# A change to a kernel

A Trainium2 kernel in raw Bass. Each change is traced through the code before it is run; then its result is given, and at the end why.

## The inputs

From the reference program:

~~~python
kernel_name = 'mk_xattn_ffn_d2_seqx_r8_3e7f0e'
~~~

The reference program's inputs, by name, type and shape:

~~~text
x: float32 [16, 128, 256]
ctx_2048: float32 [16, 128, 256]
L0_xattn_ssm_kernel: float32 [16, 256]
L0_xattn_D: float32 [16]
L0_ffn_gate_weight: float32 [16, 256]
L0_ffn_e_score_correction_bias: float32 [16]
L0_ffn_gate_w: float32 [16, 128, 256]
L0_ffn_up_w: float32 [16, 128, 256]
L0_ffn_down_w: float32 [16, 256, 128]
L0_ffn_sh_gate_w: float32 [256, 256]
L0_ffn_sh_up_w: float32 [256, 256]
L0_ffn_sh_down_w: float32 [256, 256]
L1_ffn_Wg: float32 [8, 256]
L1_ffn_W1: float32 [896, 256]
L1_ffn_W2: float32 [256, 896]
L1_ffn_W3: float32 [896, 256]
L1_ffn_A1: float32 [8, 32, 256]
L1_ffn_B1: float32 [8, 896, 32]
L1_ffn_A2: float32 [8, 32, 896]
L1_ffn_B2: float32 [8, 256, 32]
L1_ffn_A3: float32 [8, 32, 256]
L1_ffn_B3: float32 [8, 896, 32]
~~~

## The kernel

This version passes the check below. Parts that the changes do not touch are left out, as marked.

~~~python
import concourse.bass as bass
from concourse import mybir
from contextlib import ExitStack
FP32 = mybir.dt.float32
F32R = mybir.dt.float32r
BF16 = mybir.dt.bfloat16
FP16 = mybir.dt.float16
INT32 = mybir.dt.int32
ALU = mybir.AluOpType
ACT = mybir.ActivationFunctionType
AX = mybir.AxisListType
P = 128
BATCH = 16
SEQ = 128
DIM = 256
TOKENS = BATCH * SEQ
TILES = TOKENS // P
HALVES = DIM // P
# ... lines 19 to 58 left out
LORA_BLOCKS = 7
LORA_CHUNKS = LORA_BLOCKS + 1
LORA_COLS = 6 * DIM
def build(nc, a, out):
    x_rows = a["x"].rearrange("(t p) d -> p t d", p=P)
    out_rows = out.rearrange("(t p) d -> p t d", p=P)
# ... lines 65 to 67 left out
    with ExitStack() as whole:
        psum = whole.enter_context(nc.psum_tensor("psum", [P, 8, 512], FP32))
# ... lines 70 to 72 left out
        with ExitStack() as residual:
# ... lines 74 to 78 left out
            x_sb = keep("x_sb", [P, TILES, DIM])
            bias_sb, comb_idx = keep("bias_sb", [P, EXPERTS]), keep("comb_idx", [P, TILES, TOP_EXPERTS], INT32)
            with ExitStack() as layer:
# ... lines 82 to 84 left out
                with ExitStack() as memory:
                    x_parts = first_phase(nc, memory, a, x_rows, kpad_dram, y_dram, ident, x_sb, bias_sb, norm, *w, psum, banks)
                ctx_ring = far("ctx_ring", [P, CTX_SLOTS, 2 * DIM], FP32)
                with ExitStack() as memory:
                    stage = moe_phase(nc, memory, a, y_dram, slots_dram, ident, x_sb, bias_sb, comb_idx, *x_parts, *w, ctx_ring, banks)
            w = [keep(n, [P, LORA_CHUNKS, LORA_COLS], F32R) for n in ("lora_w_hi", "lora_w_lo")]
            with ExitStack() as memory:
                tail_phase(nc, memory, a, stage, slots_dram, out_rows, ident, x_sb, comb_idx, norm, *w, ctx_ring, banks)
# ... lines 93 to 111 left out
def first_phase(nc, memory, a, x_rows, kpad_dram, y_dram, ident, x_sb, bias_sb, norm, w_hi, w_lo, psum, banks):
# ... lines 113 to 132 left out
    with ExitStack() as s:
# ... lines 134 to 162 left out
        def _(sp):
            def load_x(i):
                sp.dma_start(x_sb[:, 4 * i:4 * i + 4, :], x_rows[:, 4 * i:4 * i + 4, :]).then_inc(x_loaded[i], 16)
# ... lines 166 to 200 left out
        def _(pool):
            def find_rstd(tiles, step, n):
                nc.gpsimd.tensor_scalar_add(rstd[:, tiles], meanvar[:, tiles, 1], EPS).then_inc(step, 1)
                nc.gpsimd.tensor_scalar_mul(shift[:, tiles], meanvar[:, tiles, 0], -1.0)
                pool.wait_ge(step, n + 1)
                nc.gpsimd.tensor_tensor(rstd[:, tiles], rstd[:, tiles], minus_half[:, tiles], ALU.pow)\
                  .then_inc(step, 1)
                pool.wait_ge(step, n + 2)
                nc.gpsimd.tensor_tensor(shift[:, tiles], shift[:, tiles], rstd[:, tiles], ALU.mult).then_inc(step, 1)
# ... lines 210 to 215 left out
            def weights_low(k):
                pool.wait_ge(hi_split, 2 * k + 2)
                nc.gpsimd.dma_start(w_lo[:, W_ORDER[k], :], a["moe_weights"][W_ORDER[k]], accum_op=ALU.add)\
                  .then_inc(lo_split if k else first_low, 16)
            def x_low(e):
                pool.wait_ge(hi_done, e + 1)
                nc.gpsimd.tensor_tensor(token_cols(x_lo, 2 * P * e, 2 * P), x_t[:, e % X_SLOTS, :, :],
                                        token_cols(x_hi, 2 * P * e, 2 * P).bitcast(FP32), ALU.subtract).then_inc(lo_done, 1)
# ... lines 224 to 232 left out
            for n, (h, c) in enumerate(CONV_ORDER):
# ... lines 234 to 247 left out
                for first, rows, columns in (((0, low, low), (OWN, feat, high)) if distinct(n) else ((0, feat, feat),)):
                    shape = [P, HALVES * CHUNK_B, rows.shape[-1], columns.shape[-1]]
                    last = nc.gpsimd.tensor_tensor(
                        kv[:, n % KV_SLOTS, :, first:first + shape[2] * shape[3]].rearrange(
                            "p n (i j) -> p n i j", j=shape[3]),
                        rows.unsqueeze(3).broadcast_to(shape), columns.unsqueeze(2).broadcast_to(shape), ALU.mult)
# ... lines 254 to 258 left out
        def _(act):
            def normalize(tiles, pair, done):
                for k, t in enumerate(tiles):
                    last = nc.scalar.activation(y[:, pair % Y_PAIRS, k, :], x_sb[:, t, :], ACT.Identity,
# ... lines 263 to 268 left out
            def query_copy(p):
                act.wait_ge(q_transposed, p + 1)
                nc.scalar.copy(token_cols(q_t, 2 * P * p, 2 * P),
                               q_banks[p % 4][:, :].rearrange("p (c t) -> p c t", c=HALVES)).then_inc(q_copied, 1)
            def weights_high(k):
                act.wait_ge(staged[k % STAGES], 16 * (k // STAGES + 1))
                nc.scalar.copy(w_hi[:, W_ORDER[k], :], stage[:, k % STAGES, :]).then_inc(hi_split, 1)
# ... lines 276 to 283 left out
            def x_columns(e):
# ... lines 285 to 288 left out
                nc.scalar.copy(x_t[:, e % X_SLOTS, :, :], turn_bank[:, :].rearrange("p (c t) -> p c t", c=HALVES))\
                  .then_inc(xt_copied, 1)
            def x_high(e):
                act.wait_ge(xt_copied, e + 1)
                nc.scalar.copy(token_cols(x_hi, 2 * P * e, 2 * P), x_t[:, e % X_SLOTS, :, :]).then_inc(hi_done, 1)
# ... lines 294 to 419 left out
        def _(dve):
            def query_stats(i):
                dve.wait_ge(x_loaded[i], 16)
                for t in range(4 * i, 4 * i + 4):
                    nc.vector.bn_stats(stats[:, t, :], x_sb[:, t, :]).then_inc(q_stats, 1)
# ... lines 425 to 428 left out
            def query_rows(p):
# ... lines 430 to 432 left out
                for k in range(2):
                    t = 2 * p + k
                    last = nc.vector.tensor_scalar(y[:, p % Y_PAIRS, k, :], x_sb[:, t, :], meanvar[:, t, 0:1],
                                                   rstd[:, t:t + 1], ALU.subtract, ALU.mult)
                last.then_inc(q_ready, 1)
            def add_attention(e):
                tiles = slice(2 * e, 2 * e + 2)
                dve.wait_ge(att_turned, e + 1)
                nc.vector.tensor_tensor(x_sb[:, tiles, :], x_sb[:, tiles, :],
                                        back_bank(e)[:, :].rearrange("p (t d) -> p t d", t=2),
                                        ALU.add).then_inc(x_added, 1)
            def end_stats(e):
                dve.wait_ge(x_added, e + 1)
                for t in (2 * e, 2 * e + 1):
                    last = nc.vector.bn_stats(stats[:, t, :], x_sb[:, t, :])
# ... lines 448 to 453 left out
            def x_parts(e):
# ... lines 455 to 458 left out
                nc.vector.tensor_tensor(lo, x, hi.bitcast(FP32), ALU.subtract).then_inc(lo_done, 1)
            dve.wait_ge(k_loaded, 32)
            nc.vector.tensor_tensor(kpad[:, P - 1:P], kpad[:, P - 1:P], d_col[:, :], ALU.add).then_inc(d_added, 1)
# ... lines 462 to 466 left out
            for n, (h, c) in enumerate(CONV_ORDER):
# ... lines 468 to 484 left out
                for j, i, y_ji in parts:
                    shape = [P, width, j.stop - j.start, i.stop - i.start]
                    last = nc.vector.tensor_tensor(prod[:, :, j, i], y_ji,
                                                   query[:, :, i].unsqueeze(2).broadcast_to(shape), ALU.mult)
# ... lines 489 to 516 left out
def pick_first_max(dve_step, nc, values, shape, order, scratch):
# ... lines 518 to 521 left out
    dve_step(nc.vector.tensor_tensor(hit, hit, order, ALU.mult))
    dve_step(nc.vector.reduce_max(top_hit, hit, axis=AX.X))
    dve_step(nc.vector.tensor_tensor(hit, hit, top_hit_wide, ALU.is_equal))
    dve_step(nc.vector.scalar_tensor_tensor(values, hit, -BIG, values, ALU.mult, ALU.add))
    return hit
def moe_phase(nc, memory, a, y_dram, slots_dram, ident, x_sb, bias_sb, comb_idx, x_hi, x_lo, w_hi, w_lo, ctx_ring,
# ... lines 528 to 570 left out
    with ExitStack() as s:
        def sem(name):
            return s.enter_context(nc.semaphore(name))
        order_done, sigmoid_done, step, picked_ready, weights_ready, weights_stored = map(sem, (
            "order_done", "sigmoid_done", "step", "picked_ready", "weights_ready", "weights_stored"))
        gu_done, silu_done, prod_done, hi_done, down_done, out_copied = map(sem, (
            "gu_done", "silu_done", "prod_done", "hi_done", "down_done", "out_copied"))
# ... lines 578 to 637 left out
        def _(pe):
            def shared_gate_up(m):
                if m >= 2:
                    pe.wait_ge(prod_done, m - 1)
                shared_products(nc, banks, w_hi, w_lo, x_hi, x_lo, m, (0, 1)).then_inc(gu_done, 1)
            def shared_down(m):
# ... lines 644 to 646 left out
                pe.wait_ge(prod_done, m + 1)
# ... lines 648 to 694 left out
            def turn_rows(q):
# ... lines 696 to 698 left out
                else:
                    pe.wait_ge(prod_done, SHARED_STEPS)
# ... lines 701 to 705 left out
            def gate_up(q):
# ... lines 707 to 709 left out
                if q >= 2:
                    pe.wait_ge(prod_done, of_pairs(q - 1))
# ... lines 712 to 720 left out
            def turn_hidden(q):
                pe.wait_ge(prod_done, of_pairs(q + 1))
# ... lines 723 to 756 left out
        def _(act_eng):
# ... lines 758 to 761 left out
            def shared_rows(g):
# ... lines 763 to 765 left out
                for o in range(2):
                    nc.scalar.copy(shared_out[:, g % 2, 2 * o:2 * o + 2, :],
# ... lines 768 to 786 left out
            def hidden_high(q):
# ... lines 788 to 790 left out
                nc.scalar.copy(ht_hi[:, q % 2, :], ht_banks[q % 2][:, 0:DIM]).then_inc(ht_high, 1)
            def rows_high(q):
# ... lines 793 to 800 left out
                nc.scalar.copy(xt_hi[:, q % XT_SLOTS, :], turn_banks[q % 2][:, :]).then_inc(hi_done, 1)
            def y_copy(q):
# ... lines 803 to 805 left out
                nc.scalar.copy(y_out[:, q % Y_SLOTS, :], y_banks[q % 2][:, :]).then_inc(y_copied, 1)
            def gate_silu(q):
                act_eng.wait_ge(gu_done, of_pairs(q + 1) - SHARED_EARLY)
                if q >= 2:
                    act_eng.wait_ge(prod_done, of_pairs(q - 1))
# ... lines 811 to 823 left out
        def _(pool):
            def add_rows(g):
                pool.wait_ge(out_copied, 2 * (g + 1))
                nc.gpsimd.dma_start(x_sb[:, 4 * g:4 * g + 4, :], shared_out[:, g % 2, :, :], accum_op=ALU.add)\
# ... lines 828 to 847 left out
            for k in range(LOWS_EARLY, FBLOCKS):
                nc.gpsimd.dma_start(w_lo[:, W_ORDER[k], :], a["moe_weights"][W_ORDER[k]], accum_op=ALU.add)\
# ... lines 850 to 865 left out
        def _(dve):
            steps = [0]
            def dve_step(ins):
                steps[0] += 1
                ins.then_inc(step, 1)
                dve.wait_ge(step, steps[0])
# ... lines 872 to 874 left out
            def group_scores():
                dve.wait_ge(sigmoid_done, 1)
                dve_step(nc.vector.tensor_tensor(choice[:, :, 0:E], scores[:, :, :],
                                                 bias_sb[:, :].unsqueeze(1).broadcast_to([P, T, E]), ALU.add))
                for half in range(2):
                    pairs = [choice[:, :, 0:E].rearrange("p t (g q r) -> p t g q r", g=G, r=2)[:, :, :, half, r]
                             for r in range(2)]
                    into = [v[:, :, half].rearrange("p (t g) -> p t g", g=G) for v in (pair_hi, pair_lo)]
# ... lines 883 to 889 left out
                dve_step(nc.vector.tensor_tensor(flat_score, flat_top, flat_second, ALU.add))
            def pick_group(n):
# ... lines 892 to 896 left out
                else:
                    dve_step(nc.vector.tensor_tensor(g_mask[:, :, :], g_mask[:, :, :], hit, ALU.add))
            def drop_groups():
                dve_step(nc.vector.tensor_scalar(g_pen[:, :, :], g_mask[:, :, :], BIG, -BIG, ALU.mult, ALU.add))
                for per_group, op in ((g_mask, ALU.mult), (g_pen, ALU.add)):
# ... lines 902 to 916 left out
            def expert_weights():
                dve_step(nc.vector.scalar_tensor_tensor(weights[:, :, :], rest[:, :, 0:E], -2 * BIG, scores[:, :, :],
                                                        ALU.is_lt, ALU.mult))
# ... lines 920 to 923 left out
                nc.vector.tensor_tensor(weights[:, :, :], weights[:, :, :],
                                        w_sum[:, :].unsqueeze(2).broadcast_to(wide_e), ALU.mult)\
                  .then_inc(weights_ready, 1)
            def shared_product(m):
# ... lines 928 to 930 left out
                nc.vector.tensor_tensor(act[:, m % 2, :], silu[:, m % 2, :], up_banks[m % 2][:, :],
                                        ALU.mult).then_inc(prod_done, 1)
            def tile_ranges():
# ... lines 934 to 939 left out
                dve_step(nc.vector.tensor_tensor(per_expert[:, :, :], upto[:, :, :],
                                                 tiles_of[:, :].unsqueeze(1).broadcast_to(square), ALU.mult))
                dve_step(nc.vector.reduce_sum(tile_end[:, :], per_expert[:, :, :], axis=AX.X))
                dve_step(nc.vector.tensor_tensor(tile_start[:, :], tile_end[:, :], tiles_of[:, :], ALU.subtract))
            def best_slots():
                ranks = rank_bank[:, 0:T * E].rearrange("p (t e) -> p t e", e=E)
                dve_step(nc.vector.scalar_tensor_tensor(
                    slot[:, :, :], tile_start[:, :].unsqueeze(1).broadcast_to(wide_e), float(P), ranks,
                    ALU.mult, ALU.add))
                dve_step(nc.vector.scalar_tensor_tensor(slot[:, :, :], slot[:, :, :], 1.0, picked[:, :, :],
                                                        ALU.add, ALU.mult))
# ... lines 951 to 953 left out
            def tiles_and_lanes():
                dve_step(nc.vector.tensor_scalar(tile_at[:, :, :], slot_best[:, :, :], 1.0 / P,
                                                 -(1.0 / P) - 0.49609375, ALU.mult, ALU.add))
                dve_step(nc.vector.tensor_scalar_add(tile_at[:, :, :], tile_at[:, :, :], ROUNDING))
                dve_step(nc.vector.tensor_scalar_add(tile_of[:, :, :], tile_at[:, :, :], -ROUNDING))
                dve_step(nc.vector.scalar_tensor_tensor(lane_of[:, :, :], tile_of[:, :, :], -float(P),
                                                        slot_best[:, :, :], ALU.mult, ALU.add))
# ... lines 961 to 1017 left out
            def hidden_low(q):
# ... lines 1019 to 1021 left out
                nc.vector.tensor_tensor(ht_lo[:, q % 2, :], ht_banks[q % 2][:, 0:DIM],
                                        ht_hi[:, q % 2, :].bitcast(FP32), ALU.subtract).then_inc(ht_low, 1)
            def weight_products(q):
                dve.wait_ge(gathered[q % (ROW_SLOTS // 2)], 32 * (2 * q // ROW_SLOTS + 1))
                slot0 = 2 * q % ROW_SLOTS
                nc.vector.tensor_tensor(row_w[:, q % 2, :, :], rows_in[:, slot0:slot0 + 2, DIM:ROW],
                                        is_expert[:, 2 * q:2 * q + 2, :], ALU.mult).then_inc(w_mul, 1)
# ... lines 1029 to 1031 left out
            def rows_low(q):
# ... lines 1033 to 1035 left out
                nc.vector.tensor_tensor(xt_lo[:, q % XT_SLOTS, :], turn_banks[q % 2][:, :],
                                        xt_hi[:, q % XT_SLOTS, :].bitcast(FP32), ALU.subtract).then_inc(xt_low, 1)
            def hidden(q):
# ... lines 1039 to 1042 left out
                for k in range(2):
                    cols = slice(k * P, (k + 1) * P)
                    last = nc.vector.scalar_tensor_tensor(
                        h[:, q % 2, cols], sl[:, q % 2, cols], slot_w[:, q % XT_SLOTS, k:k + 1],
                        gu_banks[q % 2][:, k * DIM + P:(k + 1) * DIM], ALU.mult, ALU.mult)
                last.then_inc(prod_done, 1)
# ... lines 1049 to 1067 left out
TG = 2
GT = TG * P
NG = TILES // TG
FB = LORA_BLOCKS
LAST_CHUNK = NG * FB
FIRST_STEP, END_STEP = -FB, LAST_CHUNK + 4
# ... lines 1074 to 1083 left out
def attention_group(S):
    group = S // FB + 1
    return group if 0 <= group < NG else None
def tail_phase(nc, memory, a, stage, slots_dram, out_rows, ident, x_sb, comb_idx, norm, w_hi, w_lo, ctx_ring, banks):
# ... lines 1088 to 1092 left out
    am_hi, am_lo = (sb(n, [P, PICKS, 2, 2 * GT], F32R) for n in ("am_hi", "am_lo"))
# ... lines 1094 to 1099 left out
    x_t = sb("lora_x_t", [P, HALVES, GT])
    x_hi, x_lo = (sb(n, [P, 2, HALVES, GT], F32R) for n in ("lora_x_hi", "lora_x_lo"))
# ... lines 1102 to 1110 left out
    masks_sb = sb("masks_sb", [P, 2, PICKS, 2 * GT], BF16)
    ratio_sb = sb("ratio_sb", [P, 2, GT])
    mix = sb("mix", [P, 2, 2 * GT])
    f = sb("hid", [P, 2, PICKS, GT])
    hid_hi, hid_lo = (sb(n, [P, 2, 2, GT], F32R) for n in ("hid_hi", "hid_lo"))
    t_hi, t_lo = (sb(n, [P, HALVES, GT], F32R) for n in ("t_hi", "t_lo"))
    x_banks, out_banks, term_banks, att_banks = ([banks[b] for b in group] for group in (
        X_BANKS, OUT_BANKS, TERM_BANKS, ATT_BANKS))
    with ExitStack() as s:
# ... lines 1120 to 1125 left out
        hi_split, lo_split, gate_loaded, padding_done, ident_cast, stored = map(sem, (
            "lora_hi_split", "lora_lo_split", "gate_loaded", "padding_done", "ident_cast", "stored"))
# ... lines 1128 to 1133 left out
        logits_done, gap_ready, step, masks_ready, ratio_ready, masks_spread, ratio_spread = map(
            sem, ("logits_done", "gap_ready", "step", "masks_ready", "ratio_ready", "masks_spread",
                  "ratio_spread"))
        masks_copied, ratio_copied, first_w_done = map(sem, ("masks_copied", "ratio_copied", "first_w_done"))
        a_done, am_mul, am_hi_done, am_lo_dve, am_lo_pool = map(sem, (
            "a_done", "am_mul", "am_hi_done", "am_lo_dve", "am_lo_pool"))
        first_done, second_done, silu_done, prod_done, weighted, both_done, hi_done, lo_done, down_done = map(sem, (
            "first_done", "second_done", "silu_done", "prod_done", "weighted", "both_done", "hi_done", "lo_done",
            "down_done"))
        terms_done = sem("terms_done")
        t_mul, t_sum, t_hi_done, t_lo_done, out_done, out_added = map(sem, (
            "t_mul", "t_sum", "t_hi_done", "t_lo_done", "out_done", "out_added"))
        block = s.enter_context(nc.Block())
        def is_chunk(F):
            return 0 <= F < LAST_CHUNK
        def adds_through(t):
            return TOP_EXPERTS * min(t + 1, TG) + 3 * max(t + 1 - TG, 0)
        @block.sync
        def _(sp):
            def load_weights(k):
                sp.wait_ge(lo_split, k - STAGE_SLOTS + 1)
                sp.dma_start(stage[:, k % STAGE_SLOTS, :], lora_unit(a, k)).then_inc(staged[k % STAGE_SLOTS], 16)
            def load_context(b):
# ... lines 1157 to 1164 stand in the diff
                sp.wait_ge(gathered[t], 16)
            for k in range(STAGE_SLOTS, 2 * STAGE_SLOTS):
                load_weights(k)
            for S in range(FIRST_STEP, END_STEP):
                g, n = S // FB, S % FB
                for k in low_units(S):
                    if k + STAGE_SLOTS < W_UNITS:
                        load_weights(k + STAGE_SLOTS)
                if n == 1 and attention_group(S) is not None:
                    for t in (TG * (g + 1), TG * (g + 1) + 1):
                        if t + CTX_SLOTS < T:
# ... lines 1176 to 1182 stand in the diff
                cols = slice(which * DIM + c * P, which * DIM + (c + 1) * P)
                return w_hi[:, chunk, cols], w_lo[:, chunk, cols]
            def base(F):
                g, n = F // FB, F % FB
                if n == 0:
                    pe.wait_ge(x_low, g + 1)
                if g == 0:
                    pe.wait_ge(lo_split, 2 * (n + 2))
                if F >= 2:
                    pe.wait_ge(prod_done, 2 * (F - 1))
                for w in range(2):
                    for c in range(HALVES):
                        x = x_hi[:, g % 2, c, :], x_lo[:, g % 2, c, :]
                        for k, (wp, xp) in enumerate(split_products(weight_cols(n, w, c), x)):
                            nc.tensor.matmul(x_banks[F % 2][:, w * GT:(w + 1) * GT], wp, xp,
                                             start=(w == 0 and c == 0 and k == 0), stop=False, skip_group_check=True)
            def low_rank(F, kind):
                g, n = F // FB, F % FB
                if n == 0:
                    pe.wait_ge(am_lo_pool, 2 * g + kind + 1)
                    pe.wait_ge(am_lo_dve, 2 * g + kind + 1)
                if kind == 1:
                    pe.wait_ge(prod_done, 2 * F + 1)
                for w in range(2):
                    for half in range(HALVES):
                        cols = slice(half * GT, (half + 1) * GT)
                        am = am_hi[:, kind, w, cols], am_lo[:, kind, w, cols]
                        for k, (wp, ap) in enumerate(split_products(weight_cols(n, 2 + w, half), am)):
                            last = nc.tensor.matmul(x_banks[F % 2][:, w * GT:(w + 1) * GT], wp, ap, start=False,
                                                    stop=(half == 1 and k == 2), skip_group_check=True)
                last.then_inc(second_done if kind else first_done, 1)
            def low_rank_in(g):
# ... lines 1215 to 1217 left out
                    pe.wait_ge(lo_split, 2)
                else:
                    pe.wait_ge(masks_copied, 2 * (g + 1))
                for w in range(2):
                    for half in range(HALVES):
                        for c in range(HALVES):
                            cols = slice(w * 2 * DIM + c * DIM + half * P, w * 2 * DIM + c * DIM + (half + 1) * P)
                            w_parts = w_hi[:, FB, cols], w_lo[:, FB, cols]
                            x = x_hi[:, g % 2, c, :], x_lo[:, g % 2, c, :]
                            for k, (wp, xp) in enumerate(split_products(w_parts, x)):
                                last = nc.tensor.matmul(a_banks[w][:, half * GT:(half + 1) * GT], wp, xp,
                                                        start=(c == 0 and k == 0), stop=(c == HALVES - 1 and k == 2))
                    last.then_inc(a_done, 1)
            def terms(F):
                g, n = F // FB, F % FB
                pe.wait_ge(lo_done, 2 * F + 2)
                if F == 0:
                    pe.wait_ge(am_mul, 4)
                hid = [v[:, F % 2, :, :].rearrange("p w t -> p (w t)") for v in (hid_hi, hid_lo)]
                for half in range(HALVES):
                    if n == 0 and g >= 1:
                        pe.wait_ge(t_mul, HALVES * (g - 1) + half + 1)
# ... lines 1240 to 1246 stand in the diff
                    pe.wait_ge(ratio_copied, g + 1)
                for t in range(TG):
                    rows = slice(t * P, (t + 1) * P)
                    w = w_hi[:, n, 4 * DIM:5 * DIM], w_lo[:, n, 4 * DIM:5 * DIM]
                    for k, (hp, wp) in enumerate(split_products(
                            (hid_hi[:, F % 2, BOTH, rows], hid_lo[:, F % 2, BOTH, rows]), w)):
                        last = nc.tensor.matmul(out_banks[g % 2][:, t * DIM:(t + 1) * DIM], hp, wp,
                                                start=(n == 0 and t == 0 and k == 0), stop=False,
                                                skip_group_check=True)
# ... lines 1256 to 1269 stand in the diff
                    pe.wait_ge(am_mul, 4 * G)
                for k in range(TG):
                    b = TG * G + k
                    if b >= CTX_SLOTS:
                        pe.wait_ge(ctx_loaded[b % CTX_SLOTS], 32 * (b // CTX_SLOTS))
                    pe.wait_ge(y_ready, b + 1)
                    for m in range(HALVES):
                        last = nc.tensor.matmul(att_banks[k][:, m * DIM:(m + 1) * DIM],
                                                ctx_ring[:, b % CTX_SLOTS, m * P:(m + 1) * P], y[:, k, :],
                                                start=True, stop=True)
                    last.then_inc(scores_done, 1)
            def attention_out(G):
                for k in range(TG):
                    pe.wait_ge(exp_done, HALVES * (TG * G + k + 1))
                    pe.wait_ge(scaled_done, HALVES * (TG * G + k + 1))
                    for m in range(HALVES):
                        last = nc.tensor.matmul(att_banks[0][:, k * DIM:(k + 1) * DIM], scaled[:, k, m * P:(m + 1) * P],
                                                weights[:, k, m, :], start=(m == 0), stop=(m == HALVES - 1))
                last.then_inc(att_done, 1)
            def turn(G):
                pe.wait_ge(z_ready, G + 1)
                for c in range(HALVES):
                    for k in range(TG):
                        last = nc.tensor.transpose(att_banks[1][:, c * GT + k * P:c * GT + (k + 1) * P],
# ... lines 1294 to 1304 left out
            def spread_picks(G):
                if G == 0:
                    pe.wait_ge(ident_cast, 1)
                for kind in range(PICKS):
                    pe.wait_ge(masks_ready, PICKS * G + kind + 1)
                    for half in range(HALVES):
                        for k in range(TG):
                            picked = masks[:, kind, k, half * 4:(half + 1) * 4, :].rearrange("p e r -> p (e r)")
                            cols = slice(half * GT + k * P, half * GT + (k + 1) * P)
# ... lines 1314 to 1317 left out
                if G >= 2:
                    pe.wait_ge(out_added, TG * (G - 1))
# ... lines 1320 to 1323 left out
            for S in range(FIRST_STEP, END_STEP):
                g, n = S // FB, S % FB
                G = attention_group(S)
                if is_chunk(S) and S >= EARLY_BASE:
                    base(S)
                if is_chunk(S - 1):
                    low_rank(S - 1, 1)
                if is_chunk(S):
# ... lines 1332 to 1334 left out
                if is_chunk(S - 2):
                    terms(S - 2)
                    down(S - 2)
                if n == 2 and 1 <= g <= NG:
# ... lines 1339 to 1344 left out
                    if n == 2:
                        turn(G)
                    if n == 3:
                        logits(G)
                    if n == 3 and G == 0:
                        low_rank_in(0)
                        base(0)
                    if n == 5:
                        spread_picks(G)
                    if n == 5 and G == 0:
                        base(1)
        @block.scalar
        def _(act):
            def high_weights(k):
                if k >= STAGE_SLOTS:
                    act.wait_ge(staged[k % STAGE_SLOTS], 16 * (k // STAGE_SLOTS))
                nc.scalar.copy(w_hi[:, W_CHUNK[k // 2], (k % 2) * W_COLS:(k % 2 + 1) * W_COLS],
                               stage[:, k % STAGE_SLOTS, :]).then_inc(hi_split, 1)
            def silu(F, k):
                act.wait_ge(second_done if k else first_done, F + 1)
                if F >= 2:
                    act.wait_ge(lo_done, 2 * (F - 1))
                nc.scalar.activation(f[:, F % 2, k, :], x_banks[F % 2][:, 0:GT], ACT.Silu).then_inc(silu_done, 1)
# ... lines 1368 to 1374 stand in the diff
                    act.wait_ge(down_done, F - 1)
                nc.scalar.copy(hid_hi[:, F % 2, BOTH, :], f[:, F % 2, 0, :]).then_inc(hi_done, 1)
            def inputs_high(g, u):
                kind, w = u // 2, u % 2
                act.wait_ge(am_mul, 4 * g + u + 1)
                if g >= 1:
# ... lines 1381 to 1390 stand in the diff
                    act.wait_ge(top_done, b + 1)
                    if G >= 1:
                        act.wait_ge(att_done, G)
                    for m in range(HALVES):
                        nc.scalar.activation(weights[:, k, m, :], att_banks[k][:, m * DIM:(m + 1) * DIM], ACT.Exp,
                                             bias=minus_top[:, b, m:m + 1],
                                             accum_out=total[:, b, m:m + 1]).then_inc(exp_done, 1)
            def turned_copies(G):
                act.wait_ge(turned, G + 1)
                if G >= 1:
                    act.wait_ge(logits_done, G)
                    act.wait_ge(x_low, G)
                nc.scalar.copy(x_t[:, :, :], att_banks[1][:, :].rearrange("p (c t) -> p c t", c=HALVES))\
                  .then_inc(xt_copied, 1)
                act.wait_ge(xt_copied, G + 1)
                if G >= 2:
                    act.wait_ge(second_done, FB * (G - 1))
                nc.scalar.copy(x_hi[:, G % 2, :, :], x_t[:, :, :]).then_inc(x_hi_done, 1)
            def picks_copies(G):
                for kind in range(PICKS):
                    act.wait_ge(masks_spread, PICKS * G + kind + 1)
                    if G >= 2:
                        act.wait_ge(t_mul, HALVES * (G - 1))
                    nc.scalar.copy(masks_sb[:, G % 2, kind, :], att_banks[kind][:, :]).then_inc(masks_copied, 1)
                act.wait_ge(ratio_spread, G + 1)
                if G >= 2:
                    act.wait_ge(weighted, FB * (G - 1))
                nc.scalar.copy(ratio_sb[:, G % 2, :], out_banks[G % 2][:, 0:GT]).then_inc(ratio_copied, 1)
# ... lines 1419 to 1421 left out
            for S in range(FIRST_STEP, END_STEP):
                g, n = S // FB, S % FB
# ... lines 1424 to 1437 left out
                if n == 0 and 0 <= g < NG:
                    inputs_high(g, 0)
                    inputs_high(g, 1)
                if is_chunk(S - 1):
                    silu(S - 1, 1)
                if n == 0 and 0 <= g < NG:
                    inputs_high(g, 2)
                if n == 2 and 1 <= g <= NG:
                    terms_high(g - 1)
                if is_chunk(S):
                    silu(S, 0)
                if n == 0 and 0 <= g < NG:
                    inputs_high(g, 3)
                if is_chunk(S - 1):
# ... lines 1452 to 1455 left out
        def _(pool):
# ... lines 1457 to 1465 left out
            def gathers(S):
                G, n = S // FB + 2, S % FB
                if G < NG:
# ... lines 1469 to 1474 left out
            def weight(F):
                pool.wait_ge(prod_done, 2 * F + 2)
                if F % FB == 0:
                    pool.wait_ge(ratio_copied, F // FB + 1)
                nc.gpsimd.tensor_tensor(f[:, F % 2, 1, :], f[:, F % 2, 1, :], ratio_sb[:, F // FB % 2, :], ALU.mult)\
                  .then_inc(weighted, 1)
            def both(F):
                pool.wait_ge(weighted, F + 1)
                nc.gpsimd.tensor_tensor(f[:, F % 2, 0, :], f[:, F % 2, 0, :], f[:, F % 2, 1, :], ALU.add)\
                  .then_inc(both_done, 1)
            def inputs_low(g, u):
                kind, w = u // 2, u % 2
                pool.wait_ge(am_hi_done, 4 * g + u + 1)
                nc.gpsimd.tensor_tensor(am_lo[:, kind, w, :], mix[:, w, :], am_hi[:, kind, w, :].bitcast(FP32),
                                        ALU.subtract).then_inc(am_lo_pool, 1)
            def terms_sum(g):
                pool.wait_ge(t_mul, HALVES * (g + 1))
                nc.gpsimd.tensor_tensor(mix[:, :, 0:GT], mix[:, :, 0:GT], mix[:, :, GT:2 * GT], ALU.add).then_inc(t_sum, 1)
            def attention_rstd(first, end):
                pool.wait_ge(att_mv, end)
                nc.gpsimd.tensor_tensor(rstd[:, first:end], var_eps[:, first:end], minus_half[:, first:end], ALU.pow)\
                  .then_inc(att_rstd, 1)
            def router_rstd(G):
                tiles = slice(TG * G, TG * G + TG)
                pool.wait_ge(mv_done, G + 1)
                nc.gpsimd.tensor_tensor(rstd2[:, tiles], var_eps2[:, tiles], minus_half[:, tiles], ALU.pow)\
                  .then_inc(rstd_step, 1)
            def x_low_part(G):
                pool.wait_ge(x_hi_done, G + 1)
                nc.gpsimd.tensor_tensor(x_lo[:, G % 2, :, :], x_t[:, :, :], x_hi[:, G % 2, :, :].bitcast(FP32),
                                        ALU.subtract).then_inc(x_low, 1)
            for t in range(TG):
                gather(t, range(TOP_EXPERTS))
            nc.gpsimd.memset(choice[:, :, E:], 2 * BIG).then_inc(padding_done, 1)
            for S in range(FIRST_STEP, END_STEP):
                g, n = S // FB, S % FB
                G = attention_group(S)
                if n == 0 and G is not None:
                    for first in range(TG * G, TG * G + TG, 1 if G == 0 else TG):
# ... lines 1514 to 1527 stand in the diff
                    inputs_low(g, 2)
        @block.vector
        def _(dve):
            steps = [0]
            def dve_step(ins):
                steps[0] += 1
                ins.then_inc(step, 1)
                dve.wait_ge(step, steps[0])
            def low_weights(k):
                dve.wait_ge(hi_split, k + 1)
                cols = slice((k % 2) * W_COLS, (k % 2 + 1) * W_COLS)
                nc.vector.tensor_tensor(w_lo[:, W_CHUNK[k // 2], cols], stage[:, k % STAGE_SLOTS, :],
                                        w_hi[:, W_CHUNK[k // 2], cols].bitcast(FP32), ALU.subtract)\
                  .then_inc(lo_split, 1)
            def add_routed(t):
                rows, x = rows_back[:, t % ROW_TILES, :], x_sb[:, t, :]
                part = [rows[:, k * DIM:(k + 1) * DIM] for k in range(TOP_EXPERTS)]
                if t < TG:
                    dve.wait_ge(first_gathered[t], 16 * (TOP_EXPERTS - 1))
                    for k in range(TOP_EXPERTS - 1):
                        nc.vector.tensor_tensor(x, x, part[k], ALU.add).then_inc(added, 1)
                        dve.wait_ge(added, adds_through(t - 1) + k + 1)
                    dve.wait_ge(gathered[t], 16)
                    nc.vector.tensor_tensor(x, x, part[TOP_EXPERTS - 1], ALU.add).then_inc(added, 1)
                else:
                    dve.wait_ge(gathered[t % ROW_TILES], 16 + 16 * TOP_EXPERTS * (t // ROW_TILES))
                    nc.vector.tensor_tensor(rows[:, 0:2 * DIM], rows[:, 0:2 * DIM], rows[:, 2 * DIM:4 * DIM], ALU.add)\
                      .then_inc(added, 1)
                    for k in range(2):
                        dve.wait_ge(added, adds_through(t - 1) + k + 1)
                        nc.vector.tensor_tensor(x, x, part[k], ALU.add).then_inc(added, 1)
# ... lines 1559 to 1562 left out
                nc.vector.tensor_scalar(var_eps[:, t:t + 1], meanvar[:, t, 1:2], EPS, float(DIM), ALU.add, ALU.mult)\
                  .then_inc(att_mv, 1)
            def normalize(b):
# ... lines 1566 to 1569 left out
                nc.vector.tensor_scalar(y[:, b % TG, :], x_sb[:, b, :], meanvar[:, b, 0:1], rstd[:, b:b + 1],
                                        ALU.subtract, ALU.mult).then_inc(y_ready, 1)
# ... lines 1572 to 1587 left out
            def add_attention(G):
                tiles = slice(TG * G, TG * G + TG)
                dve.wait_ge(att_done, G + 1)
                nc.vector.tensor_tensor(x_sb[:, tiles, :], x_sb[:, tiles, :],
                                        att_banks[0][:, :].rearrange("p (t d) -> p t d", t=TG), ALU.add)\
                  .then_inc(x_added, 1)
                dve.wait_ge(x_added, G + 1)
                for t in range(TG * G, TG * G + TG):
                    nc.vector.bn_stats(stats2[:, t, :], x_sb[:, t, :]).then_inc(stats_done, 1)
# ... lines 1597 to 1601 left out
            def router_input(G):
# ... lines 1603 to 1605 left out
                for k in range(TG):
                    t = TG * G + k
                    last = nc.vector.tensor_scalar(z[:, k, :], x_sb[:, t, :], meanvar2[:, t, 0:1], rstd2[:, t:t + 1],
                                                   ALU.subtract, ALU.mult)
                last.then_inc(z_ready, 1)
            def router_top(G):
# ... lines 1612 to 1622 left out
                nc.vector.tensor_tensor(gap[:, :], best[:, 1, :, 7], best[:, 1, :, 6], ALU.subtract)\
# ... lines 1624 to 1630 left out
                dve_step(nc.vector.scalar_tensor_tensor(hit[:, 1, :, :], hit[:, 0, :, :], -2.0, hit[:, 1, :, :],
                                                        ALU.mult, ALU.add))
# ... lines 1633 to 1637 left out
                                          hit[:, kind, :, :].unsqueeze(3).broadcast_to([P, TG, E, RANK]))\
                      .then_inc(masks_ready, 1)
                dve.wait_ge(ratio_ready, G + 1)
                dve_step(nc.vector.tensor_scalar_add(first_sum[:, :], ratio[:, :], 1.0))
                nc.vector.reciprocal(first_w[:, TG * G:TG * G + TG], first_sum[:, :]).then_inc(first_w_done, 1)
            def inputs_product(g, u):
                kind, w = u // 2, u % 2
                dve.wait_ge(a_done, 2 * g + w + 1)
                if u == 2:
                    dve.wait_ge(am_lo_pool, 2 * g + 1)
                if u == 3:
                    dve.wait_ge(am_lo_dve, 2 * g + 1)
                dve.wait_ge(masks_copied, PICKS * g + kind + 1)
                a_bank = (att_banks if g else term_banks)[w]
                nc.vector.tensor_tensor(mix[:, w, :], a_bank[:, :], masks_sb[:, g % 2, kind, :], ALU.mult)\
                  .then_inc(am_mul, 1)
            def inputs_low(g, u):
                kind, w = u // 2, u % 2
                dve.wait_ge(am_hi_done, 4 * g + u + 1)
                nc.vector.tensor_tensor(am_lo[:, kind, w, :], mix[:, w, :], am_hi[:, kind, w, :].bitcast(FP32),
                                        ALU.subtract).then_inc(am_lo_dve, 1)
            def product(F, k):
# ... lines 1660 to 1665 stand in the diff
                    nc.vector.tensor_tensor(hid_lo[:, F % 2, which, :], f[:, F % 2, which, :],
                                            hid_hi[:, F % 2, which, :].bitcast(FP32), ALU.subtract).then_inc(lo_done, 1)
# ... lines 1668 to 1688 stand in the diff
            nc.vector.tensor_copy(ident_16[:, :], ident[:, :]).then_inc(ident_cast, 1)
            for k in range(EARLY_UNITS):
                low_weights(k)
            add_routed(0)
            normalize(0)
            add_routed(1)
            find_top(0)
            normalize(1)
            find_inverse(0)
            scale_context(0)
            find_top(1)
            find_inverse(1)
            scale_context(1)
            for S in range(FIRST_STEP, END_STEP):
                g, n = S // FB, S % FB
                G = attention_group(S)
                of_group = n == 0 and 0 <= g < NG
                batches = range(TG * G, TG * G + TG) if G else ()
                after = 1 <= g <= NG
                if of_group:
                    inputs_low(g, 1)
                    inputs_product(g, 2)
                for b in batches:
                    if n == 0:
                        normalize(b)
                    if n == 1:
                        find_top(b)
                if n == 2 and after:
                    masked_terms(g - 1)
                if n == 2 and G is not None:
                    add_attention(G)
                if n == 3 and after:
                    add_out(g - 1)
                if n in (3, 6) and S // FB + 2 < NG:
                    add_routed(TG * (g + 2) + (0 if n == 3 else 1))
                if n == 4 and G is not None:
                    router_top(G)
                if n == 5 and G is not None:
# ... lines 1727 to 1732 stand in the diff
                    for b in batches:
                        find_inverse(b)
                    for b in batches:
                        scale_context(b)
                if is_chunk(S):
                    product(S, 0)
                if of_group:
                    inputs_low(g, 3)
                if n == 2 and after:
                    terms_low(g - 1)
                if n == 2 and G is not None:
                    router_input(G)
                if n == 6 and G is not None:
                    inputs_product(G, 0)
                if is_chunk(S - 1):
                    hidden_low(S - 1)
                if n == 6 and G is not None:
                    inputs_product(G, 1)
                for k in low_units(S):
                    low_weights(k)
def lora_weights(inputs):
    import numpy as np
# ... lines 1755 to 1808 left out
~~~

## The check

Each version is built for the chip and then run in the instruction-level simulator with its race detector on. The run must end, and the outputs must be finite and agree with the reference within bounds. A version can fail by a data race, a semaphore race, a deadlock, NaN or inf, wrong values, a read of memory that it has not written, or a refusal by the build. The simulator fills memory that was never written with NaN and refuses most reads of bytes that still belong to an earlier tile.

## Change 1, to the kernel above

~~~diff
--- before.py
+++ after.py
@@ -1157,8 +1157,10 @@
                 sp.wait_ge(scaled_done, HALVES * (b - CTX_SLOTS + 1))
                 load_ctx(sp, a, ctx_ring, b, ctx_loaded[b % CTX_SLOTS])
             def store(g):
-                sp.wait_ge(out_added, TG * (g + 1))
-                sp.dma_start(out_rows[:, TG * g:TG * g + TG, :], x_sb[:, TG * g:TG * g + TG, :]).then_inc(stored, 16)
+                step = TG if g < NG - 1 else 1
+                for t in range(TG * g, TG * g + TG, step):
+                    sp.wait_ge(out_added, t + step)
+                    sp.dma_start(out_rows[:, t:t + step, :], x_sb[:, t:t + step, :]).then_inc(stored, 16)
             sp.dma_start(gate_sb[:, :, :], a["lora_gate"]).then_inc(gate_loaded, 16)
             for t in range(TG):
                 sp.wait_ge(first_gathered[t], 16 * (TOP_EXPERTS - 1))
@@ -1176,7 +1178,7 @@
                             load_context(t + CTX_SLOTS)
                 if n == 3 and 1 <= g <= NG:
                     store(g - 1)
-            sp.wait_ge(stored, 16 * NG)
+            sp.wait_ge(stored, 16 * (NG - 1 + TG))
         @block.tensor
         def _(pe):
             def weight_cols(chunk, which, c):
@@ -1240,7 +1242,7 @@
                     for j, (wp, hp) in enumerate(split_products(weight_cols(n, 5, half), hid)):
                         last = nc.tensor.matmul(term_banks[half][:, :], wp, hp, start=(n == 0 and j == 0),
                                                 stop=(n == FB - 1 and j == 2))
-                last.then_inc(terms_done, 1)
+                    last.then_inc(terms_done, 1)
             def down(F):
                 g, n = F // FB, F % FB
                 if n == 0:
@@ -1256,14 +1258,18 @@
                 last.then_inc(down_done, 1)
             def low_rank_out(g):
                 pe.wait_ge(t_lo_done, g + 1)
-                for t in range(TG):
-                    for half in range(HALVES):
+                for half in range(HALVES):
+                    if half == 1 and g == NG - 1:
+                        pe.wait_ge(t_lo_done, NG + 1)
+                    for t in range(TG):
                         rows = slice(t * P, (t + 1) * P)
                         cols = slice(4 * DIM + half * DIM, 4 * DIM + (half + 1) * DIM)
                         w = w_hi[:, FB, cols], w_lo[:, FB, cols]
                         for k, (hp, wp) in enumerate(split_products((t_hi[:, half, rows], t_lo[:, half, rows]), w)):
                             last = nc.tensor.matmul(out_banks[g % 2][:, t * DIM:(t + 1) * DIM], hp, wp, start=False,
                                                     stop=(half == 1 and k == 2), skip_group_check=True)
+                        if half == 1 and g == NG - 1 and t < TG - 1:
+                            last.then_inc(out_done, 1)
                 last.then_inc(out_done, 1)
             def scores(G):
                 if G >= 1:
@@ -1368,7 +1374,7 @@
             def hidden_high(F):
                 act.wait_ge(weighted, F + 1)
                 if F >= 2:
-                    act.wait_ge(terms_done, F - 1)
+                    act.wait_ge(terms_done, HALVES * (F - 1))
                 nc.scalar.copy(hid_hi[:, F % 2, SECOND, :], f[:, F % 2, 1, :]).then_inc(hi_done, 1)
                 act.wait_ge(both_done, F + 1)
                 if F >= 2:
@@ -1381,10 +1387,15 @@
                     act.wait_ge(second_done if kind else first_done, FB * g)
                 nc.scalar.copy(am_hi[:, kind, w, :], mix[:, w, :]).then_inc(am_hi_done, 1)
             def terms_high(g):
-                act.wait_ge(t_sum, g + 1)
                 if g >= 1:
                     act.wait_ge(out_done, g)
-                nc.scalar.copy(t_hi[:, :, :], mix[:, :, 0:GT]).then_inc(t_hi_done, 1)
+                if g < NG - 1:
+                    act.wait_ge(t_sum, g + 1)
+                    nc.scalar.copy(t_hi[:, :, :], mix[:, :, 0:GT]).then_inc(t_hi_done, 1)
+                    return
+                for half in range(HALVES):
+                    act.wait_ge(t_sum, g + half + 1)
+                    nc.scalar.copy(t_hi[:, half, :], mix[:, half, 0:GT]).then_inc(t_hi_done, 1)
             def exponentials(G):
                 for k in range(TG):
                     b = TG * G + k
@@ -1514,14 +1525,14 @@
                         attention_rstd(first, first + (1 if G == 0 else TG))
                 if n == 0 and 0 <= g < NG:
                     inputs_low(g, 0)
-                if n == 2 and 1 <= g <= NG:
+                if n == 2 and 1 <= g < NG:
                     terms_sum(g - 1)
                 if n == 2 and G is not None:
                     router_rstd(G)
                 if n == 3 and G is not None:
                     x_low_part(G)
                 gathers(S)
-                if is_chunk(S - 1):
+                if is_chunk(S - 1) and S < LAST_CHUNK:
                     weight(S - 1)
                     both(S - 1)
                 if n == 0 and 0 <= g < NG:
@@ -1660,6 +1671,14 @@
                 dve.wait_ge(silu_done, 2 * F + k + 1)
                 nc.vector.tensor_tensor(f[:, F % 2, k, :], f[:, F % 2, k, :], x_banks[F % 2][:, GT:2 * GT], ALU.mult)\
                   .then_inc(prod_done, 1)
+            def weight_last(F):
+                dve.wait_ge(ratio_copied, F // FB + 1)
+                dve.wait_ge(prod_done, 2 * F + 2)
+                nc.vector.tensor_tensor(f[:, F % 2, 1, :], f[:, F % 2, 1, :], ratio_sb[:, F // FB % 2, :], ALU.mult)\
+                  .then_inc(weighted, 1)
+                dve.wait_ge(weighted, F + 1)
+                nc.vector.tensor_tensor(f[:, F % 2, 0, :], f[:, F % 2, 0, :], f[:, F % 2, 1, :], ALU.add)\
+                  .then_inc(both_done, 1)
             def hidden_low(F):
                 for i, which in enumerate((SECOND, BOTH)):
                     dve.wait_ge(hi_done, 2 * F + i + 1)
@@ -1668,21 +1687,36 @@
             def masked_terms(g):
                 dve.wait_ge(am_lo_pool, 2 * min(g + 2, NG))
                 dve.wait_ge(am_lo_dve, 2 * min(g + 2, NG))
-                dve.wait_ge(terms_done, FB * (g + 1))
+                if g < NG - 1:
+                    dve.wait_ge(terms_done, HALVES * FB * (g + 1))
                 for half in range(HALVES):
+                    if g == NG - 1:
+                        dve.wait_ge(terms_done, HALVES * FB * NG - HALVES + half + 1)
                     by_kind = [v.rearrange("p (w t) -> p w t", w=PICKS) for v in (mix[:, half, :],
                                                                                  term_banks[half][:, :])]
                     nc.vector.tensor_tensor(by_kind[0], by_kind[1],
                                             masks_sb[:, g % 2, :, half * GT:(half + 1) * GT], ALU.mult)\
                       .then_inc(t_mul, 1)
+                    if g == NG - 1:
+                        dve.wait_ge(t_mul, HALVES * g + half + 1)
+                        nc.vector.tensor_tensor(mix[:, half, 0:GT], mix[:, half, 0:GT], mix[:, half, GT:2 * GT], ALU.add)\
+                          .then_inc(t_sum, 1)
             def terms_low(g):
-                dve.wait_ge(t_hi_done, g + 1)
-                nc.vector.tensor_tensor(t_lo[:, :, :], mix[:, :, 0:GT], t_hi[:, :, :].bitcast(FP32), ALU.subtract)\
-                  .then_inc(t_lo_done, 1)
+                if g < NG - 1:
+                    dve.wait_ge(t_hi_done, g + 1)
+                    nc.vector.tensor_tensor(t_lo[:, :, :], mix[:, :, 0:GT], t_hi[:, :, :].bitcast(FP32), ALU.subtract)\
+                      .then_inc(t_lo_done, 1)
+                    return
+                for half in range(HALVES):
+                    dve.wait_ge(t_hi_done, g + half + 1)
+                    nc.vector.tensor_tensor(t_lo[:, half, :], mix[:, half, 0:GT], t_hi[:, half, :].bitcast(FP32),
+                                            ALU.subtract).then_inc(t_lo_done, 1)
             def add_out(g):
                 dve.wait_ge(out_done, g + 1)
                 dve.wait_ge(first_w_done, g + 1)
                 for k, t in enumerate(range(TG * g, TG * g + TG)):
+                    if k >= 1 and g == NG - 1:
+                        dve.wait_ge(out_done, g + k + 1)
                     nc.vector.scalar_tensor_tensor(
                         x_sb[:, t, :], out_banks[g % 2][:, k * DIM:(k + 1) * DIM], first_w[:, t:t + 1], x_sb[:, t, :],
                         ALU.mult, ALU.add).then_inc(out_added, 1)
@@ -1727,6 +1761,8 @@
                     router_masks(G)
                 if is_chunk(S - 1):
                     product(S - 1, 1)
+                if S == LAST_CHUNK:
+                    weight_last(S - 1)
                 if of_group:
                     inputs_product(g, 3)
                 if n == 1:
~~~

### Trace

1. Hunks in order. TILES=16, TG=2, NG=8, FB=7, LAST_CHUNK=56, S from -7 to 59.
- `store`: for g=7 two DMAs of one tile each; `out_added`, `stored`, `x_sb`, `out_rows`.
- final wait: `stored` at 16*(NG-1+TG).
- `terms`: `terms_done` incremented per half; `term_banks`.
- `low_rank_out`: half outermost, a second `t_lo_done` wait, an extra `out_done` for g=7; `out_banks`.
- `hidden_high`: `terms_done` threshold doubled.
- `terms_high`: for g=7 per half; `t_sum`, `t_hi_done`, `t_hi`.
- Pool loop: `terms_sum(7)`, `weight(55)` and `both(55)` removed.
- DVE `weight_last`: new; `f`, `ratio_sb`, `weighted`, `both_done`.
- `masked_terms`, `terms_low`, `add_out`: per half or per tile for g=7; `t_mul`, `t_sum`, `t_lo_done`, `out_done`.
- DVE loop: `weight_last(55)` at S=56.

2. Stores. g=0..6 give 7 DMAs and g=7 gives 2, so 9*16=144 = 16*(8-1+2). Waits: g=0 has t=0, step=2, so 2; g=3 has t=6, so 8; g=7 has t=14 waiting for 15 and t=15 waiting for 16. Each scalar_tensor_tensor in `add_out` increments `out_added` once, 16 in all. The store of tile 14 may run while DVE writes tile 15, but these are different bytes of `x_sb`. The counts agree.

3. `terms_done`. F=0 brings 2, F=27 brings 56, F=55 brings 112. `hidden_high(F)` must wait for the end of terms(F-2), which is 2*(F-1): F=2 waits 2, F=30 waits 58, F=55 waits 108. `masked_terms(g)` for g=0 waits 14 and for g=6 waits 98. For g=7 the thresholds are 112-2+0+1=111 and 112. Increment 111 is half 0 of terms(55). Does DVE then read a bank that PE is writing? It reads `term_banks[0]` while the half 1 matmuls go to `term_banks[1]`, a different list member and bank. No collision arises there. Some waits in omitted lines may exist, but no printed one keeps the old count.

4. Removed Pool work. Pool's `weight` waited for `prod_done` 2F+2 and, for F%FB==0, `ratio_copied`. `weight_last(55)` waits for `ratio_copied` 8 and `prod_done` 112, then for its own `weighted` 56 before the addition. F=55 uses `f[:, 1, ...]` and `ratio_sb[:, 1, :]`, all in SBUF, legal for a DVE tensor_tensor. The same-engine read after write of `f[:, 1, 1, :]` is covered by `dve.wait_ge(weighted, F + 1)`.

5. Can the new DVE increments of `weighted` and `both_done` mix with Pool's? Pool reaches 55 in each with F=54. DVE ran `hidden_low(54)` at S=55, whose wait `hi_done` 110 follows ACT's wait for `both_done` 55; that in turn follows Pool's `weighted` 55. DVE's increments to 56 therefore come after all of Pool's. ACT's `hidden_high(55)` waits for 56 of each. The change of owner is ordered.

6. `t_sum`. Pool runs g-1=0..6 and reaches 7. DVE adds 8 and 9 in `masked_terms(7)` at S=58. DVE has earlier passed `terms_low(6)`, which waits for `t_hi_done` 7, posted by ACT after `t_sum` 7. So this handover is ordered too. Inside the new block the read of `mix[:, half, :]` follows the wait for `t_mul` 14+half+1, that is 15 and 16, so each product is complete before its sum.

7. The per-half chain for g=7: ACT waits for `t_sum` 8, 9 and posts `t_hi_done` 8, 9. DVE `terms_low` waits for 8, 9 and posts `t_lo_done` 8, 9. PE waits for 8 before half 0 and 9 before half 1. ACT overwriting `t_hi[:, 1, :]` while PE reads `t_hi[:, 0, rows]` touches other bytes. Old readers of `t_hi` are finished: `act.wait_ge(out_done, g)` asks for 7, and groups 0..6 post one each. That also frees `t_lo`, since DVE's write follows ACT's `t_hi_done`.

8. Does the chain close into a cycle? At S=56 DVE does product(55,1), `weight_last(55)`, then `hidden_low(55)`; ACT's `hidden_high(55)` needs only the first two. At S=57 PE runs terms(55) after `lo_done` 112. At S=58 DVE multiplies both halves, ACT copies, DVE subtracts. At S=59 come `add_out(7)` and store(7). Each wait points back to earlier work, so no deadlock shows.

9. Matmul order in `low_rank_out`. Each output column still receives half 0 before half 1, with `start=False` throughout. The bits were set by `down`, whose only start is n=0, t=0, k=0. Exchanging the loops keeps every element's sum order. `stop` falls on half 1, k=2 for each t. The call site is in omitted lines; a call for g=7 is implied by `add_out(7)`.

10. `out_done` for g=7. The extra increment is at half=1, t=0, giving 8; the final one, on t=1, gives 9. What is PE still to do when 8 arrives? After half=1, t=0, k=2 the loop goes to t=1 of half=1: three matmuls into `out_banks[1][:, 256:512]`, with no further wait. PE's only wait in that half, `pe.wait_ge(t_lo_done, NG + 1)`, is already behind it.

11. DVE in `add_out(7)`: `dve.wait_ge(out_done, g + 1)` asks for 8 and `first_w_done` for 8. Then k=0 reads `out_banks[7 % 2][:, 0:256]`. Only for k=1 is 9 asked for. Are the two column ranges in different banks? psum is `[P, 8, 512]` FP32, and `out_banks` takes one entry of `banks` per member; the two ranges together fill 512 columns * 4 = 2048 bytes, exactly one bank. Both accesses span all 128 partitions, so every quadrant is shared.

12. The bytes differ, so would that be enough? The Trainium skill's page "PSUM — Partial Sum Buffer" says that a TensorE write and a VectorE read in one bank and quadrant at once are a collision even at disjoint columns, and that the guard must be by bank and quadrant. Nothing orders PE's three t=1 matmuls against DVE's k=0 read: the read depends on 8, the matmuls wait on nothing from DVE. Before the change `out_done` for g=7 came only after every matmul into the bank, so the pair was ordered.

13. Could `first_w_done` or the preceding DVE work close it? `first_w_done` 8 was posted by group 7's router work, long before. DVE's previous work is `terms_low(7)`, half 1, which posts `t_lo_done` 9, and this is what releases PE's half 1. DVE then waits for 8 and starts just as PE proceeds with t=1. The overlap is probable in time too, not only unordered.

14. Weighing: the counts, owner changes and values all hold, and the stores are sound. The one fault found is the split `out_done`, which lets DVE read `out_banks[1]` columns 0:256 while PE writes columns 256:512 of the same bank. It is unordered on every schedule. The forecast is a PSUM bank conflict in the last group's `add_out`, reported as a data race. The remaining doubt is whether the detector works by bank or by bytes.

Verdict before the run: it fails with a data race (chance of passing: 12 in 100).

### Result

The version failed with a data race.

~~~text
PsumBankConflict: PSUM bank conflict (core 0): DVE READ(psum) and the earlier PE WRITE(psum) both use PSUM bank 3, partitions 0-31, and nothing orders them: the earlier instruction is PE instruction #4577 and engine DVE is only synchronized with PE instructions through #4574.
Prior Instruction I-10163 :  PE Matmult out=[dt.float32@psum_set+1792:[[4096, 128], [1, 256]]] in=[dt.float32r@lora_w_hi_set+12032:[[12288, 128], [1, 256]], dt.float32r@t_lo_set+384:[[512, 128], [1, 128]]] start_tensor_calc=False stop_tensor_calc=True tile_size=(128, 128) tile_position=(0, 0)  update:S[out_done]++1
Current Instruction I-13140 : DVE TensorScalarPtr wait:S[first_w_done]>=8 out=[dt.float32@x_sb_set+3584:[[4096, 128], [1, 256]]] in=[dt.float32@psum_set+1536:[[4096, 128], [1, 256]], dt.float32@lora_first_w_set+14:[[16, 128], [1, 1]], dt.float32@x_sb_set+3584:[[4096, 128], [1, 256]]] op0=AluOpType.mult reverse0=False op1=AluOpType.add reverse1=False apply_transpose=False is_tensor_scalar_addr=False is_scalar_tensor_tensor=True is_tensor_tensor_scan=False negate_second_output=False  update:S[out_added]++1
~~~

## Trying a fix

Steps 10 to 12 found it: DVE's tile 14 read at 1536 is synchronized through #4574, while #4577 writes 1792 in bank 3. One `out_done` must follow every matmul into the bank, so the early increment and its paired wait go; per-half work and per-tile stores stay.

~~~diff
--- before.py
+++ after.py
@@ -1269,6 +1269,4 @@
                             last = nc.tensor.matmul(out_banks[g % 2][:, t * DIM:(t + 1) * DIM], hp, wp, start=False,
                                                     stop=(half == 1 and k == 2), skip_group_check=True)
-                        if half == 1 and g == NG - 1 and t < TG - 1:
-                            last.then_inc(out_done, 1)
                 last.then_inc(out_done, 1)
             def scores(G):
@@ -1716,6 +1714,4 @@
                 dve.wait_ge(first_w_done, g + 1)
                 for k, t in enumerate(range(TG * g, TG * g + TG)):
-                    if k >= 1 and g == NG - 1:
-                        dve.wait_ge(out_done, g + k + 1)
                     nc.vector.scalar_tensor_tensor(
                         x_sb[:, t, :], out_banks[g % 2][:, k * DIM:(k + 1) * DIM], first_w[:, t:t + 1], x_sb[:, t, :],
~~~

`out_done` again rises once per group, to 8, on the final matmul of `low_rank_out(7)`, so `add_out(7)` reads bank 3 only after PE has left it. Removing the wait for 9 avoids a deadlock on a count never reached. `out_added` still reaches 16 and `stored` 144. The message arose near the end of DVE's program, so little remains that it could hide; the handovers of `weighted` and `t_sum` are ordered. Chance of passing: 93 in 100.

The patched version passed the check.

The run confirms that one `out_done` after all of `low_rank_out(7)` closes the fault and that the per-half chain and the split stores pass with it; the patched version was not run on a chip. The patch cures the fault. It gives up the overlap of tile 14's addition with the t=1 matmuls, while each tile's store still follows its own `out_added`. The two hunks were tested only together.

## Why change 1 failed

The rule that decides is that a PSUM bank is guarded by bank and quadrant, not by address; it comes from the Trainium skill's page "PSUM — Partial Sum Buffer". Before the change the single trailing `last.then_inc(out_done, 1)` protected these lines, since the group's count came only after its last matmul.

A chip would be exposed too (not run there). The skill page reports that a TensorE write against a VectorE read in one bank and quadrant raises `PSUM_COLLISION` even at disjoint columns, mostly with wrong data read, when the two overlap in time.

The trace in hindsight. Steps 10 to 12 decided it, and they hold. The counts of steps 2, 3 and 6 and the handover in step 5 agree with the passing run. The result settles the doubt in step 14 whether the detector works by bank or by bytes: for this PE write and DVE read in PSUM it works by bank and quadrant. Step 9 took the `low_rank_out(7)` call from omitted lines, and the message's prior instruction confirms it. Step 3 left open waits on `terms_done` in omitted lines; the patched version keeps the new counts and passes, so no such wait breaks the check.

To carry over. When a completion signal is split so that a reader may start on part of a PSUM tile, check whether the producer's remaining matmuls write the bank that the reader reads in any quadrant that it reads. Disjoint columns of one bank and quadrant do not make the early read safe.
